# A change to a kernel

A Trainium2 kernel in raw Bass. Each change is traced through the code before it is run; then its result is given, and at the end why.

## The inputs

From the reference program:

~~~python
kernel_name = 'mk_seq_postln_d1_jaxref_r8_f908d2'
_drawn_inputs = setup_inputs
def setup_inputs(seed: int=0):
    np.random.seed(seed)
    _w = jnp.asarray
    def _L0_attn_setup():
        import jax, jax.numpy as jnp
        import numpy as np
        B, S, H, N, D = (2, 256, 128, 16, 64)
        PAD = -30000.0
        key = jax.random.key(seed)
        kx, kqkv, kout, krpe = jax.random.split(key, 4)
        x = jax.random.normal(kx, (B, S, H), jnp.float32)
        qkv = jax.random.normal(kqkv, (H, 3, N, D), jnp.float32) * H ** (-0.5)
        out_w = jax.random.normal(kout, (N, D, H), jnp.float32) * (N * D) ** (-0.5)
        rpe_bias = jax.random.normal(krpe, (N, S), jnp.float32) * 0.02
        return {'x': x, 'qkv': qkv, 'out_w': out_w, 'rpe_bias': rpe_bias}
    _L0_attn_in = _L0_attn_setup()
    def _L0_ffn_setup():
        import jax, jax.numpy as jnp
        import numpy as np
        DIM = 128
        def _reference_tuple_inner(x, W_r, W_k, W_v, mu_r, mu_k):
            B, T, C = x.shape
            x_prev = jnp.concatenate([jnp.zeros((B, 1, C), x.dtype), x[:, :-1, :]], axis=1)
            xr = mu_r * x + (1.0 - mu_r) * x_prev
            xk = mu_k * x + (1.0 - mu_k) * x_prev
            r = jax.nn.sigmoid(jnp.einsum('btc,dc->btd', xr, W_r))
            k = jnp.einsum('btc,dc->btd', xk, W_k)
            k_act = jnp.square(jax.nn.relu(k))
            out = r * jnp.einsum('btc,dc->btd', k_act, W_v)
            new_state = x[:, -1, :]
            return (out, new_state)
        key = jax.random.key(seed)
        ks = jax.random.split(key, 6)
        B, T, C = (8, 256, DIM)
        x = jax.random.normal(ks[0], (B, T, C), dtype=jnp.float32)
        s = 1.0 / np.sqrt(C)
        W_r = jax.random.uniform(ks[1], (C, C), jnp.float32, -s, s)
        W_k = jax.random.uniform(ks[2], (C, C), jnp.float32, -s, s)
        W_v = jax.random.uniform(ks[3], (C, C), jnp.float32, -s, s)
        mu_r = jax.random.uniform(ks[4], (C,), jnp.float32)
        mu_k = jax.random.uniform(ks[5], (C,), jnp.float32)
        return {'x': x, 'W_r': W_r, 'W_k': W_k, 'W_v': W_v, 'mu_r': mu_r, 'mu_k': mu_k}
    _L0_ffn_in = _L0_ffn_setup()
    _d = {'L0_attn_x': _L0_attn_in['x'], 'L0_attn_qkv': _L0_attn_in['qkv'], 'L0_attn_out_w': _L0_attn_in['out_w'], 'L0_attn_rpe_bias': _L0_attn_in['rpe_bias'], 'L0_ffn_W_r': _L0_ffn_in['W_r'], 'L0_ffn_W_k': _L0_ffn_in['W_k'], 'L0_ffn_W_v': _L0_ffn_in['W_v'], 'L0_ffn_mu_r': _L0_ffn_in['mu_r'], 'L0_ffn_mu_k': _L0_ffn_in['mu_k']}
    _x0 = _d['L0_attn_x']
    _d['L0_attn_x'] = jax.random.normal(jax.random.fold_in(jax.random.key(seed), 1), (4, 1024, 128), dtype=_x0.dtype)
    del _x0
    return _d
def setup_inputs(seed=0):
    import zlib
    import numpy as np
    out = dict(_drawn_inputs(seed))
    spreads = {}
    factors = {'L0_attn_rpe_bias': 6.542, 'L0_ffn_W_r': 3.161, 'L0_ffn_mu_r': 6.247}
    for name, (base, spread) in spreads.items():
        noise = np.random.default_rng([zlib.crc32(name.encode()), seed]).standard_normal(out[name].shape)
        drawn = base * np.exp(spread * noise) if base else spread * noise
        out[name] = jnp.asarray(drawn.astype(out[name].dtype))
    for name, factor in factors.items():
        out[name] = (out[name] * factor).astype(out[name].dtype)
    return out
~~~

## The kernel

This version passes the check below. Parts that the changes do not touch are left out, as marked.

~~~python
import concourse.bass as bass
from concourse import mybir
from contextlib import ExitStack
F32 = mybir.dt.float32
F32R = mybir.dt.float32r
ALU = mybir.AluOpType
ACT = mybir.ActivationFunctionType
BATCH, SEQ, C = 4, 1024, 128
HEADS, D, SPAN = 16, 64, 256
P = 128
PAIRS = HEADS // 2
PAIR_STEPS = BATCH * PAIRS
TILES = SEQ // P
GROUP = 4
NEAR = SPAN + P
FAR = SEQ - NEAR
# ... lines 17 to 20 left out
SCALE = -(D ** -0.5)
ROWS = [(h, i) for g in range(TILES // GROUP) for h in range(2) for i in range(GROUP * g, GROUP * g + GROUP)]
NROWS = len(ROWS)
# ... lines 24 to 34 left out
    width = P * (ROWS[r][1] + 1)
# ... lines 36 to 47 left out
PROJ_SLOTS = (2, 3, 5, 7, 10, 14)
NPROJ = len(PROJ_SLOTS)
OUT_PROJ, LN1_RSTD, LN1 = 0, 1, 2
X1_T, SHIFT = 4, 4
RK_PROJ, GATE = 9, 11
# ... lines 53 to 59 stand in the diff
def build(nc, x, qkv, out_w, rpe, w_r, w_k, w_v, mu_r, mu_k, out):
    seq_d = nc.dram_tensor("bias_by_distance", (HEADS, P, 4 * P), F32, kind="Internal").ap()
    toeplitz = bass.AP(seq_d.tensor, P - 1, [[P * 4 * P, HEADS], [4 * P - 1, P], [1, NEAR]])
    mix_d = nc.dram_tensor("mix_transposed", (PAIR_STEPS, P, SEQ), F32, kind="Internal").ap()
    xt_d = nc.dram_tensor("x_transposed", (BATCH, P, SEQ), F32, kind="Internal").ap()
    x_tiles = x.rearrange("b (t p) c -> p (b t) c", p=P)
    x_rows = x.rearrange("b s c -> (b s) c")
    out_rows = out.rearrange("b s c -> (b s) c")
    qkv_pairs = qkv.rearrange("c m (r h) d -> r c m (h d)", h=2)
    wo_pairs = out_w.rearrange("(r h) d c -> (h d) r c", h=2)
    with ExitStack() as ctx:
        def sb(name, shape, dt=F32):
            return ctx.enter_context(nc.sbuf_tensor(name, shape, dt))
        def ps(name, shape):
            return ctx.enter_context(nc.psum_tensor(name, shape, F32))
        def sem(name):
            return ctx.enter_context(nc.semaphore(name))
        ident = sb("ident", [P, P])
        wo = sb("wo", [P, PAIRS, C])
        w_t = sb("w_t", [P, 3, C])
        mu = sb("mu", [P, 4])
# ... lines 81 to 94 stand in the diff
        inv = sb("inv", [P, NROWS])
        pt = [[sb(f"pt{h}{g}", [P, GROUP * (g + 1), GROUP * P]) for g in range(2)] for h in range(2)]
        mix_sb = [sb(f"mix_sb{g}", [P, GROUP * P]) for g in range(2)]
        mix_tile = sb("mix_tile", [P, PAIRS, P])
        x_res = sb("x_res", [P, C])
        y1 = sb("y1", [P, C])
        o_tile = sb("o_tile", [P, C])
        x1 = sb("x1", [P, C])
        x1_t = sb("x1_t", [P, 1 + SEQ])
        shift = sb("shift", [P, 2, P])
        xr_t = sb("xr_t", [P, P])
        xk_t = sb("xk_t", [P, P])
        gate1, k_act, y2 = xr_t, xk_t, y1
        y3, gate = shift[:, 0, :], shift[:, 1, :]
        stats = sb("stats", [P, 2, 6])
# ... lines 110 to 116 stand in the diff
        stats_l = sb("stats_last", [P, 2, TILES, 6])
# ... lines 118 to 124 stand in the diff
        upper = pt[1][0][:, 0:2, :]
        w_raw = pt[1][1][:, 0, 0:3 * C].rearrange("p (a c) -> p a c", a=3)
        seq_sb = x1_t[0:HEADS, 1:1 + 4 * P]
        ps_rows = ps("ps_rows", [P, 2 * SEQ])
        ps_s = [ps_rows[:, SEQ * k:SEQ * k + SEQ] for k in range(2)]
        ps_t = [ps(f"ps_t{k}", [P, 4 * P]) for k in range(2)]
        ps_o = ps("ps_o", [P, GROUP * P])
        ps_m = ps("ps_m", [P, 4 * P])
        s_in_x, s_in_w, s_in_rpe, s_in_mu = sem("in_x"), sem("in_w"), sem("in_rpe"), sem("in_mu")
        s_const = sem("const")
        s_zero = sem("zero")
        s_setup_t = sem("setup_transposed")
        s_xt = sem("xt_copied")
        s_wt = sem("wt_copied")
        s_rpe_t = sem("rpe_t")
        s_seq_mm = sem("seq_matmul")
        s_seq = sem("seq_ready")
# ... lines 142 to 156 stand in the diff
        s_inv = sem("inverted")
        s_norm = sem("normalised")
        s_tr = sem("transposed")
        s_ev = [sem("evacuated_dve"), sem("evacuated_act")]
        s_pv = sem("mixed")
        s_o = sem("mix_evacuated")
        s_mix_d = [sem(f"mix_in_dram{g}") for g in range(2)]
        s_xres, s_mixt = sem("x_res_loaded"), sem("mix_tile_loaded")
        s_e1, s_e4, s_e6, s_e8 = sem("out_projected"), sem("x1_transposed"), sem("rk_projected"), sem("v_projected")
        s_chain = sem("tile_chain")
        s_ln = sem("log_var")
        s_rstd = sem("rstd_ready")
# ... lines 169 to 195 stand in the diff
            if slot + LEAD < NROWS:
                return [(n, slot + LEAD)]
            return [(n + 1, slot + LEAD - NROWS)] if more else []
        block = ctx.enter_context(nc.Block())
        @block.sync
# ... lines 201 to 311 stand in the diff
                             o_l[:, WIDE * P * w:WIDE * P * (w + 1)].rearrange("p (t c) -> p t c", c=C))\
                    .then_inc(last["stored"], 16)
            sp.wait_ge(last["stored"], 16 * TILES // WIDE)
            sp.wait_ge(s_store, 16 * (BATCH - 1) * TILES + 16)
        @block.gpsimd
        def _(pool):
# ... lines 318 to 320 left out
                               pattern=[[-1, P]], channel_multiplier=1).then_inc(s_const, 1)
            pool.memset(upper, 1.0).then_inc(s_const, 1)
# ... lines 323 to 329 stand in the diff
            def normalise(n, r):
                width = P * (ROWS[r][1] + 1)
                pool.wait_ge(s_inv, NROWS * n + r + 1)
# ... lines 333 to 339 stand in the diff
                cols = columns(w)
                pool.wait_ge(last["relu_k"], w + 1)
                nc.gpsimd.tensor_tensor(k_l[:, cols], k_l[:, cols], k_l[:, cols], ALU.mult)\
                    .then_inc(last["k_squared"], 1)
        @block.scalar
        def _(act):
            nc.scalar.preload_act_table_set("natural_log_exp_and_others")
# ... lines 347 to 358 stand in the diff
                if c < 4:
                    which, at = chunk_of(m, c)
                    dst, scale = ((q_hi, SCALE), (k_hi, 1.0))[which]
                    half = slice(512 * at, 512 * at + 512)
# ... lines 363 to 374 stand in the diff
                row = prob[:, r % PSLOTS, 0:width]
                nc.scalar.activation(row, row, ACT.Exp, bias=low[:, r:r + 1], scale=-1.0,
                                     accum_out=total[:, r:r + 1]).then_inc(s_exp, 1)
            def evacuate(n, k):
                r, b0, nb = BANKS[k]
# ... lines 380 to 385 stand in the diff
                                     ACT.Copy).then_inc(s_ev[1], 1)
            def tile_step(n, slot):
                e = n - TILE_LAG
                for which, at in ((0, LN1_RSTD), (1, LN2_RSTD)):
                    if slot == at:
                        act.wait_ge(s_chain, CH * (e + 1) + (3 if which == 0 else 12))
                        nc.scalar.activation(lnv[:, which:which + 1], mv[:, which, 1:2], ACT.Ln,
                                             bias=eps[:, 0:1]).then_inc(s_ln, 1)
                        act.wait_ge(s_ln, 2 * e + which + 1)
                        nc.scalar.activation(rstd[:, which:which + 1], lnv[:, which:which + 1], ACT.Exp,
# ... lines 396 to 404 stand in the diff
                    nc.scalar.activation(k_act[:, :], ps_m[:, P:2 * P], ACT.Relu).then_inc(s_sig, 1)
            copy_x(0)
            for c in range(NPROJ):
# ... lines 408 to 414 stand in the diff
                for slot in range(NROWS):
                    if more and slot in PROJ_SLOTS:
                        project(n + 1, PROJ_SLOTS.index(slot))
                    if tile_too:
                        tile_step(n, slot)
                    for k in range(NBANKS):
                        if BANKS[k][0] == slot and EVACUATOR[k] == "1":
# ... lines 422 to 428 stand in the diff
                nc.scalar.activation(lnv_l[:, which, tiles], mv_l[:, which, tiles, 1], ACT.Ln, bias=eps[:, 0:1])\
                    .then_inc(last[f"ln{which + 1}"], 1)
                act.wait_ge(last[f"ln{which + 1}"], w + 1)
                nc.scalar.activation(rstd_l[:, which, tiles], lnv_l[:, which, tiles], ACT.Exp, scale=-0.5)\
                    .then_inc(last[f"rstd{which + 1}"], 1)
            def copy_x1(w):
                cols = columns(w)
                act.wait_ge(s_chain, CH * ((BATCH - 1) * TILES) + 6)
# ... lines 437 to 464 left out
        def _(dve):
            dve.sem_inc(s_biased, 2)
            dve.sem_inc(s_ev[0], EVACUATED[0])
            dve.sem_inc(s_ev[1], EVACUATED[1])
            dve.sem_inc(s_o, 1)
            dve.sem_inc(s_chain, CH)
            dve.sem_inc(s_store, 16)
            dve.sem_inc(s_mix_d[0], 16)
            dve.sem_inc(s_mix_d[1], 16)
# ... lines 474 to 480 stand in the diff
                dve.wait_ge(s_hi, 4 * m + c + 1)
                which, at = chunk_of(m, c)
                hi, lo, scale = ((q_hi, q_lo, SCALE), (k_hi, k_lo, 1.0))[which]
                half = slice(512 * at, 512 * at + 512)
                nc.vector.scalar_tensor_tensor(out=lo[:, half], in0=proj_bank(m, c), scalar=scale,
                                               in1=hi[:, half].bitcast(F32), op0=ALU.mult, op1=ALU.subtract)\
                    .then_inc(s_lo, 1)
            def bias(n, r):
# ... lines 489 to 502 stand in the diff
                nc.vector.reciprocal(inv[:, r:r + 1], total[:, r:r + 1]).then_inc(s_inv, 1)
            def evacuate(n, k):
                r, b0, nb = BANKS[k]
# ... lines 506 to 511 stand in the diff
            def store_mix(n, g):
                dve.wait_ge(s_pv, 2 * n + g + 3)
                dve.wait_ge(s_mix_d[g], 16 * n + 16)
                nc.vector.tensor_copy(mix_sb[g][:, :], ps_o[:, :]).then_inc(s_o, 1)
            def tile_step(n, slot):
                e = n - TILE_LAG
                def link(ins, k):
                    ins.then_inc(s_chain, 1)
                    dve.wait_ge(s_chain, CH * (e + 1) + k)
                if slot == OUT_PROJ:
                    dve.wait_ge(s_e1, e + 1)
# ... lines 523 to 529 stand in the diff
                    nc.vector.tensor_scalar(x1[:, :], y1[:, :], mv[:, 0, 0:1], rstd[:, 0:1],
# ... lines 531 to 543 stand in the diff
                    dve.wait_ge(s_sig, e + 1)
                    nc.vector.tensor_tensor(k_act[:, :], k_act[:, :], k_act[:, :], ALU.mult)
                    nc.vector.tensor_scalar(gate1[:, :], gate, 1.0, None, ALU.add).then_inc(s_chain, 1)
                if slot == GATE:
                    dve.wait_ge(s_chain, CH * (e + 1) + 7)
                    nc.vector.reciprocal(gate, gate1[:, :]).then_inc(s_chain, 1)
                if slot == V_PROJ:
                    dve.wait_ge(s_e8, e + 1)
                    dve.wait_ge(s_chain, CH * (e + 1) + 8)
# ... lines 553 to 559 stand in the diff
                    dve.wait_ge(s_store, 16 * e + 16)
                    nc.vector.tensor_scalar(o_tile[:, :], y3, mv[:, 1, 0:1], rstd[:, 1:2],
                                            ALU.subtract, ALU.mult).then_inc(s_chain, 1)
# ... lines 563 to 575 left out
            def step(n, prev, tile_too, more):
                for slot in range(NROWS):
                    for row in rows_ahead(n, more, slot):
                        bias(*row)
                    for row in rows_ahead(n, more, slot - 1):
                        invert(*row)
                    if more and slot in PROJ_SLOTS[:4]:
                        project(n + 1, PROJ_SLOTS.index(slot))
# ... lines 584 to 596 stand in the diff
                dve.wait_ge(last["x_loaded"], 16)
                dve.wait_ge(last["out_projected"], w + 1)
                nc.vector.tensor_tensor(y1_l[:, cols], ps_s[0][:, cols], x_cur[:, cols], ALU.add)\
# ... lines 600 to 602 left out
            def norm_stats(which, w, y):
                for t in each(w):
# ... lines 605 to 611 stand in the diff
            def normed(which, w, y, dst, done):
                dve.wait_ge(last[f"rstd{which + 1}"], w + 1)
                for t in each(w):
                    ins = nc.vector.tensor_scalar(dst[:, P * t:P * t + P], y[:, P * t:P * t + P],
                                                  mv_l[:, which, t, 0:1], rstd_l[:, which, t:t + 1],
                                                  ALU.subtract, ALU.mult)
                ins.then_inc(done, 1)
# ... lines 619 to 678 left out
        def _(pe):
# ... lines 680 to 685 left out
            def transpose_x(b):
                pe.wait_ge(s_in_x, 16 if b == 0 else 32)
# ... lines 688 to 694 stand in the diff
            transpose_x(0)
            def wait_chunk(m, c):
                if 0 <= c < 4:
                    pe.wait_ge(s_lo, 4 * m + c + 1)
                else:
                    pe.wait_ge(s_v, 2 * m + (c - 3 if c > 0 else 0))
            def wait_tile(e, matmuls):
                if matmuls in (0, 1):
                    pe.wait_ge(s_chain, CH * (e + matmuls) + (9 if matmuls == 0 else 1))
                elif matmuls == 2:
                    pe.wait_ge(s_x1t, e + 1)
                elif matmuls == 3:
                    pe.wait_ge(s_sig, e + 1)
                else:
# ... lines 709 to 716 stand in the diff
                if tile_too:
# ... lines 718 to 734 stand in the diff
                pe.wait_ge(s_biased, NROWS * n + r + 3 - rows_since(r))
                at, width = score_at(r), P * (i + 1)
                cut = BANK - at % BANK
                for c0, c1 in ((0, min(cut, width)), (cut, width)):
# ... lines 739 to 747 stand in the diff
                for k in (k for k in range(NBANKS) if BANKS[k][0] == r):
# ... lines 749 to 751 left out
                    for b in range(nb):
                        at = P * (b0 + b)
# ... lines 754 to 775 stand in the diff
                    wait_chunk(n + 1, sum(at <= slot for at in PROJ_SLOTS) - 1)
                if slot in TILE_MATMULS:
                    wait_tile(e, TILE_MATMULS.index(slot))
                if slot == OUT_PROJ:
                    pe.wait_ge(s_mixt, 16 * e + 16)
# ... lines 781 to 816 left out
            def step(n, prev, tile_too, more):
                for slot in range(NROWS):
                    for row in rows_ahead(n, more, slot):
                        score(*row)
                    if more and slot in PROJ_SLOTS:
# ... lines 822 to 837 stand in the diff
                pe.wait_ge(s_o, 2 * (PAIR_STEPS - 1) + w + 2)
                for t in range(WIDE):
                    ins = nc.tensor.matmul(ps_s[1][:, P * (WIDE * w + t):P * (WIDE * w + t) + P],
# ... lines 841 to 857 left out
            def project_v(w):
                pe.wait_ge(last["k_squared"], w + 1)
                for t in range(WIDE * w, WIDE * (w + 1)):
                    ins = nc.tensor.matmul(ps_s[1][:, P * t:P * t + P], k_l[:, P * t:P * t + P], w_t[:, 2, :],
# ... lines 862 to 873 stand in the diff
            project_last_pair(1)
            tile_step(PAIR_STEPS, RK_PROJ)
# ... lines 876 to 899 left out
~~~

## The check

Each version is built for the chip and then run in the instruction-level simulator with its race detector on. The run must end, and the outputs must be finite and agree with the reference within bounds. A version can fail by a data race, a semaphore race, a deadlock, NaN or inf, wrong values, a read of memory that it has not written, or a refusal by the build. The simulator fills memory that was never written with NaN and refuses most reads of bytes that still belong to an earlier tile.

## Change 1, to the kernel above

~~~diff
--- before.py
+++ after.py
@@ -53,7 +53,7 @@
 V_PROJ, LN2_RSTD, LN2 = 12, 13, 13
 TILE_MATMULS = (OUT_PROJ, X1_T, RK_PROJ, V_PROJ)
 WIDE = 4
-MIX_FAR = 0
+MIX_FAR = (2, 5)
 MIX_NEAR = 11
 TILE_LAG = PAIRS + 1
 CH = 13
@@ -81,14 +81,11 @@
         eps = sb("eps", [P, 1])
         one = sb("one", [P, 1])
         x_cur = sb("x_cur", [P, SEQ])
-        w_cur = sb("w_cur", [P, 3, P])
+        w_cur = [sb(f"w_cur{a}", [P, 3, P]) for a in range(2)]
         q_hi, q_lo, k_hi, k_lo = (sb(n, [P, SEQ], F32R) for n in ("q_hi", "q_lo", "k_hi", "k_lo"))
-        v_new = sb("v_new", [P, 2, TILES, P])
-        q_st = [sb(f"q_st{h}", [P, SEQ], F32R) for h in range(2)]
-        kh_st = [sb(f"kh_st{h}", [P, SEQ], F32R) for h in range(2)]
-        kl_st = [sb(f"kl_st{h}", [P, SEQ], F32R) for h in range(2)]
-        v_cur = sb("v_cur", [P, TILES, P])
-        table = sb("table", [P, 2, SEQ])
+        v_pair = [sb(f"v_pair{a}", [P, TILES, P]) for a in range(2)]
+        stacks = [sb(f"stacks{a}", [P, 6, SEQ], F32R) for a in range(2)]
+        table = [sb(f"table{a}", [P, 2, SEQ]) for a in range(2)]
         prob = sb("prob", [P, PSLOTS, SEQ])
         low = sb("low", [P, NROWS])
         total = sb("total", [P, NROWS])
@@ -110,7 +107,7 @@
         mv = sb("mv", [P, 2, 2])
         lnv = sb("lnv", [P, 2])
         rstd = sb("rstd", [P, 2])
-        mix_last = sb("mix_last", [P, PAIRS - 1, SEQ])
+        mix_last = [stacks[0][:, k, :].bitcast(F32) for k in range(6)] + [table[0][:, 0, :]]
         x_last = x_cur[:, :].rearrange("p (t c) -> p t c", c=C)
         y1_l, x1_l, shr_l, shk_l, xr_l, xk_l, gate_l, k_l = (prob[:, k, :] for k in range(8))
         y3_l, o_l = shr_l, shk_l
@@ -118,7 +115,7 @@
         mv_l = sb("mv_last", [P, 2, TILES, 2])
         lnv_l = sb("lnv_last", [P, 2, TILES])
         rstd_l = sb("rstd_last", [P, 2, TILES])
-        x_t = mix_last[:, 0:BATCH, :].rearrange("p b s -> p (b s)")
+        x_t = pt[0][1][:, :, :].rearrange("p a s -> p (a s)")
         x_in = prob[:, 0:BATCH, :].rearrange("p a (t c) -> p (a t) c", c=C)
         rpe_in = pt[0][0][0:HEADS, 0, 0:SPAN]
         rpe_t = pt[0][0][:, 1, 0:2 * HEADS].rearrange("p (a n) -> p a n", a=2)
@@ -142,15 +139,15 @@
         s_seq_dram = sem("seq_in_dram")
         s_xt_dram = sem("xt_in_dram")
         s_mu = sem("mu_ready")
-        s_load = sem("pair_loaded")
+        s_w = [sem(f"pair_weights_loaded{a}") for a in range(2)]
+        s_x = sem("x_transposed_loaded")
         s_proj = sem("projected")
         s_hi = sem("hi_ready")
         s_lo = sem("lo_ready")
         s_v = sem("v_ready")
         s_first = [sem(f"first_half{h}") for h in range(2)]
         s_stack = [sem(f"stacked{h}") for h in range(2)]
-        s_table = [sem(f"table{h}") for h in range(2)]
-        s_vcur = sem("v_cur_loaded")
+        s_table = [[sem(f"table{a}{h}") for h in range(2)] for a in range(2)]
         s_score = sem("scored")
         s_biased = sem("biased")
         s_exp = sem("exped")
@@ -169,27 +166,23 @@
         s_x1t = sem("x1_t_ready")
         s_sig = sem("exp_gate")
         s_store = sem("stored")
-        s_own = sem("own_instruction")
         last = {k: sem(f"last_{k}") for k in (
             "x_loaded", "mix_loaded", "out_projected", "pair_projected", "part1", "y1", "stats1", "mv1", "ln1",
             "rstd1", "x1", "x1_transposed", "x1_t", "shifted", "xrk", "rk_projected", "relu_k", "k_squared", "gate", "log_gate",
             "v_projected", "y2", "y3", "stats2", "mv2", "ln2", "rstd2", "out", "stored")}
-        def lone(e):
-            e.sem_inc(s_own, 1)
-        def drive(e, step, before_tiles=lambda: None):
-            step(0, prev=False, tile_too=False, more=True)
-            with e.Fori(1, TILE_LAG) as n:
-                step(n, prev=True, tile_too=False, more=True)
-            before_tiles()
-            with e.Fori(TILE_LAG, PAIR_STEPS - 1) as n:
-                step(n, prev=True, tile_too=True, more=True)
-            step(PAIR_STEPS - 1, prev=True, tile_too=True, more=False)
+        def drive(step):
+            for n in range(PAIR_STEPS):
+                step(n, prev=n > 0, tile_too=n >= TILE_LAG, more=n + 1 < PAIR_STEPS)
         def proj_bank(m, c):
-            if isinstance(m, int) and m == 0:
+            if m == 0:
                 return (ps_m[:, :], ps_o[:, :], ps_s[1][:, 0:512], ps_s[1][:, 512:])[c % 4]
             return ps_m[:, :]
         def chunk_of(m, c):
-            return (c % 2, c // 2) if isinstance(m, int) and m == 0 else (c // 2, c % 2)
+            return (c % 2, c // 2) if m == 0 else (c // 2, c % 2)
+        def q_st(h, n):
+            return stacks[n % 2][:, 3 * h, :]
+        def k_st(h, n, low_part):
+            return stacks[n % 2][:, 3 * h + 1 + low_part, :]
         def columns(w):
             return slice(WIDE * P * w, WIDE * P * (w + 1))
         def rows_ahead(n, more, slot):
@@ -201,111 +194,110 @@
         def _(sp):
             sp.dma_start(x_in[:, 0:TILES, :], x_tiles[:, 0:TILES, :]).then_inc(s_in_x, 16)
             sp.dma_start(rpe_in, rpe).then_inc(s_in_rpe, 16)
-            sp.dma_start(w_cur[:, :, :], qkv_pairs[0, :, :, :]).then_inc(s_load, 16)
+            sp.dma_start(w_cur[0][:, :, :], qkv_pairs[0, :, :, :]).then_inc(s_w[0], 16)
             sp.dma_start(x_in[:, TILES:, :], x_tiles[:, TILES:, :]).then_inc(s_in_x, 16)
-            for n, w in enumerate((w_r, w_k, w_v)):
-                sp.dma_start(w_raw[:, n, :], w).then_inc(s_in_w, 16)
+            for a, w in enumerate((w_r, w_k, w_v)):
+                sp.dma_start(w_raw[:, a, :], w).then_inc(s_in_w, 16)
+            sp.dma_start(w_cur[1][:, :, :], qkv_pairs[1, :, :, :]).then_inc(s_w[1], 16)
             sp.dma_start(wo[:, :, :], wo_pairs).then_inc(s_in_w, 16)
-            for n, m in enumerate((mu_r, mu_k)):
-                sp.dma_start(mu[:, n:n + 1], m.rearrange("(c a) -> c a", a=1)).then_inc(s_in_mu, 16)
-            def stack(h, done, cols=slice(0, SEQ)):
+            for a, m in enumerate((mu_r, mu_k)):
+                sp.dma_start(mu[:, a:a + 1], m.rearrange("(c a) -> c a", a=1)).then_inc(s_in_mu, 16)
+            def stack_q(n, h, done, cols=slice(0, SEQ)):
+                own, dst = slice(D * h, D * h + D), q_st(h, n)
+                sp.dma_start(dst[0:D, cols].bitcast(F32), q_hi[own, cols].bitcast(F32)).then_inc(done, 16)
+                sp.dma_start(dst[D:P, cols].bitcast(F32), q_lo[own, cols].bitcast(F32)).then_inc(done, 16)
+            def stack_k(n, h, done, cols=slice(0, SEQ)):
                 own = slice(D * h, D * h + D)
-                for dst, top, bottom in ((q_st[h], q_hi, q_lo), (kh_st[h], k_hi, k_hi), (kl_st[h], k_lo, k_lo)):
-                    sp.dma_start(dst[0:D, cols].bitcast(F32), top[own, cols].bitcast(F32)).then_inc(done, 16)
-                    sp.dma_start(dst[D:P, cols].bitcast(F32), bottom[own, cols].bitcast(F32)).then_inc(done, 16)
+                for dst, part in ((k_st(h, n, 0), k_hi), (k_st(h, n, 1), k_lo)):
+                    for rows in (slice(0, D), slice(D, P)):
+                        sp.dma_start(dst[rows, cols].bitcast(F32), part[own, cols].bitcast(F32)).then_inc(done, 16)
+            def load_table(n):
+                for h in range(2):
+                    sp.dma_start(table[n % 2][:, h, FAR:], toeplitz[n % PAIRS * 2 + h, :, :])\
+                        .then_inc(s_table[n % 2][h], 16)
+            first, second = slice(0, SEQ // 2), slice(SEQ // 2, SEQ)
             sp.wait_ge(s_lo, 2)
-            stack(0, s_first[0], slice(0, SEQ // 2))
+            stack_q(0, 0, s_first[0], first)
+            stack_k(0, 0, s_first[0], first)
             sp.wait_ge(s_seq, 2)
             copies = seq_sb.unsqueeze(1).broadcast_to([HEADS, P, 4 * P])
             sp.dma_start(seq_d[0:2, :, :], copies[0:2, :, :]).then_inc(s_seq_dram, 16)
-            stack(1, s_first[1], slice(0, SEQ // 2))
+            stack_q(0, 1, s_first[1], first)
+            stack_k(0, 1, s_first[1], first)
             sp.wait_ge(s_seq_dram, 16)
-            sp.wait_ge(s_zero, 1)
+            sp.wait_ge(s_zero, 2)
+            load_table(0)
+            sp.wait_ge(s_lo, 4)
             for h in range(2):
-                sp.dma_start(table[:, h, FAR:], toeplitz[h, :, :]).then_inc(s_table[h], 16)
-            sp.wait_ge(s_proj, NPROJ)
-            sp.sem_inc(s_load, 16)
-            sp.dma_start(w_cur[:, :, :], qkv_pairs[1, :, :, :]).then_inc(s_load, 16)
-            sp.wait_ge(s_lo, 4)
-            stack(0, s_stack[0], slice(SEQ // 2, SEQ))
-            sp.wait_ge(s_v, 2)
-            sp.dma_start(v_cur[:, :, :], v_new[:, 0, :, :]).then_inc(s_vcur, 16)
-            stack(1, s_stack[1], slice(SEQ // 2, SEQ))
+                stack_q(0, h, s_stack[h], second)
+                stack_k(0, h, s_stack[h], second)
+            sp.wait_ge(s_xt, BATCH)
+            sp.dma_start(xt_d.rearrange("b c s -> c b s"), x_t.rearrange("p (b s) -> p b s", b=BATCH))\
+                .then_inc(s_xt_dram, 16)
             sp.dma_start(seq_d[2:, :, :], copies[2:, :, :]).then_inc(s_seq_dram, 16)
-            sp.wait_ge(s_xt, BATCH)
-            sp.dma_start(xt_d.rearrange("b c s -> c b s"), mix_last[:, 0:BATCH, :]).then_inc(s_xt_dram, 16)
             sp.wait_ge(s_seq_dram, 32)
             sp.wait_ge(s_xt_dram, 16)
-            def loads(m):
-                sp.wait_ge(s_proj, NPROJ * m)
-                lone(sp)
-                sp.dma_start(w_cur[:, :, :], qkv_pairs[bass.ds(m % PAIRS, 1), :, :, :]).then_inc(s_load, 16)
-                sp.dma_start(x_cur[:, :], xt_d[bass.ds(m // PAIRS % BATCH, 1), :, :]).then_inc(s_load, 16)
+            def load_weights(m):
+                sp.wait_ge(s_proj, NPROJ * (m - 1))
+                sp.dma_start(w_cur[m % 2][:, :, :], qkv_pairs[m % PAIRS, :, :, :]).then_inc(s_w[m % 2], 16)
+            def load_x_transposed(b):
+                sp.wait_ge(s_proj, NPROJ * PAIRS * b)
+                sp.dma_start(x_cur[:, :], xt_d[b, :, :]).then_inc(s_x, 16)
             def store_mix(n, g):
                 sp.wait_ge(s_o, 2 * n + g + 2)
-                lone(sp)
-                sp.dma_start(mix_d[bass.ds(n, 1), :, GROUP * P * g:GROUP * P * (g + 1)], mix_sb[g][:, :])\
-                    .then_inc(s_mix_d[g], 16)
-            def tile_loads(n, pairs=0):
-                sp.wait_ge(s_chain, CH * (n - TILE_LAG) + 1)
-                lone(sp)
-                sp.dma_start(x_res[:, :], x_rows[bass.ds((n - TILE_LAG) * P, P), :]).then_inc(s_xres, 16)
+                sp.dma_start(mix_d[n, :, GROUP * P * g:GROUP * P * (g + 1)], mix_sb[g][:, :]).then_inc(s_mix_d[g], 16)
+            def tile_loads(e):
+                sp.wait_ge(s_chain, CH * e + 1)
+                sp.dma_start(x_res[:, :], x_rows[e * P:e * P + P, :]).then_inc(s_xres, 16)
                 for g in range(2):
-                    sp.wait_ge(s_mix_d[g], 16 * (pairs or n - 1) + 16)
-                    lone(sp)
+                    sp.wait_ge(s_mix_d[g], 16 * PAIRS * (e // TILES + 1) + 16)
                 tiles = mix_d.rearrange("(b r) d (t s) -> b t d r s", r=PAIRS, s=P)
-                e = n - TILE_LAG
-                sp.dma_start(mix_tile[:, :, :], tiles[bass.ds(e // TILES, 1), bass.ds(e % TILES, 1), :, :, :])\
-                    .then_inc(s_mixt, 16)
+                sp.dma_start(mix_tile[:, :, :], tiles[e // TILES, e % TILES, :, :, :]).then_inc(s_mixt, 16)
+            def tile_store(e):
+                sp.wait_ge(s_chain, CH * e + 2 * CH)
+                sp.dma_start(out_rows[e * P:e * P + P, :], o_tile[:, :]).then_inc(s_store, 16)
             def load_mix_last(first, end):
                 for g in range(2):
                     sp.wait_ge(s_mix_d[g], 16 * (PAIR_STEPS - PAIRS + end) + 16)
-                sp.dma_start(mix_last[:, first:end, :], mix_d[PAIR_STEPS - PAIRS + first:PAIR_STEPS - PAIRS + end, :, :]
-                             .rearrange("r d s -> d r s")).then_inc(last["mix_loaded"], 16)
-            def tile_store(n):
-                sp.wait_ge(s_chain, CH * (n - TILE_LAG) + 2 * CH)
-                lone(sp)
-                sp.dma_start(out_rows[bass.ds((n - TILE_LAG) * P, P), :], o_tile[:, :]).then_inc(s_store, 16)
-            def restack(n, h):
-                rows = NROWS - GROUP * (1 - h)
-                sp.wait_ge(s_score, NROWS * n + rows)
-                stack(h, s_stack[h])
-                sp.wait_ge(s_biased, NROWS * n + rows + 2)
-                lone(sp)
-                sp.dma_start(table[:, h, FAR:],
-                             toeplitz[bass.ds((n + 1) % PAIRS * 2 + h, 1), :, :]).then_inc(s_table[h], 16)
+                for k in range(first, end):
+                    sp.dma_start(mix_last[k], mix_d[PAIR_STEPS - PAIRS + k, :, :]).then_inc(last["mix_loaded"], 16)
             def step(n, prev, tile_too, more):
-                if prev:
-                    sp.wait_ge(s_v, 2 * n + 2)
-                    sp.wait_ge(s_pv, 2 * n + 2)
-                    lone(sp)
-                    sp.dma_start(v_cur[:, :, :], v_new[:, bass.ds(n % 2, 1), :, :]).then_inc(s_vcur, 16)
+                if more and n > 0:
+                    sp.wait_ge(s_biased, NROWS * n + 2)
+                    load_table(n + 1)
+                elif more:
+                    load_table(n + 1)
+                if n + 2 < PAIR_STEPS:
+                    load_weights(n + 2)
                 if more:
-                    sp.wait_ge(s_lo, 4 * n + 8)
-                    lone(sp)
-                    restack(n, 0)
-                if not more:
+                    sp.wait_ge(s_lo, 4 * n + 6)
+                    if n > 0:
+                        sp.wait_ge(s_score, NROWS * n)
+                    for h in range(2):
+                        stack_q(n + 1, h, s_stack[h])
+                else:
+                    sp.wait_ge(s_x, 16 * BATCH)
                     sp.wait_ge(s_proj, NPROJ * PAIR_STEPS)
-                    sp.wait_ge(s_load, 32 * (PAIR_STEPS + 1))
                     sp.dma_start(x_last, x_tiles[:, TILES * (BATCH - 1):, :]).then_inc(last["x_loaded"], 16)
-                    tile_loads(PAIR_STEPS, pairs=PAIR_STEPS - PAIRS)
+                    sp.wait_ge(s_biased, NROWS * n + 2)
                     load_mix_last(0, PAIRS - 2)
                 if prev:
                     store_mix(n - 1, 1)
                 if more:
-                    restack(n, 1)
-                if tile_too and more:
-                    tile_loads(n + 1)
-                if more:
-                    loads(n + 2)
-                else:
+                    sp.wait_ge(s_lo, 4 * n + 8)
+                    for h in range(2):
+                        stack_k(n + 1, h, s_stack[h])
+                if n + 1 >= TILE_LAG:
+                    tile_loads(n + 1 - TILE_LAG)
+                if not more:
                     load_mix_last(PAIRS - 2, PAIRS - 1)
+                store_mix(n, 0) if more else None
+                if (n + 2) % PAIRS == 0 and n + 2 < PAIR_STEPS:
+                    load_x_transposed((n + 2) // PAIRS)
                 if tile_too:
-                    tile_store(n)
-                if more:
-                    store_mix(n, 0)
-            drive(sp, step, before_tiles=lambda: tile_loads(TILE_LAG))
-            tile_store(PAIR_STEPS)
+                    tile_store(n - TILE_LAG)
+            drive(step)
+            tile_store(PAIR_STEPS - TILE_LAG)
             for w in range(TILES // WIDE):
                 sp.wait_ge(last["out"], w + 1)
                 sp.dma_start(out.rearrange("b (t p) c -> b p t c", p=P)[BATCH - 1, :, WIDE * w:WIDE * (w + 1), :],
@@ -323,7 +315,8 @@
             pool.wait_ge(s_const, 3)
             pool.affine_select(out=upper, in_=upper, compare_op=ALU.is_gt, fill=0.0, base=-(NEAR - 1),
                                pattern=[[P, 2], [1, 4 * P]], channel_multiplier=1).then_inc(s_const, 1)
-            pool.memset(table[:, :, 0:FAR], 0.0).then_inc(s_zero, 1)
+            for a in range(2):
+                pool.memset(table[a][:, :, 0:FAR], 0.0).then_inc(s_zero, 1)
             pool.memset(x1_t[:, 0:1], 0.0).then_inc(s_zero, 1)
             pool.memset(eps[:, :], EPS).then_inc(s_zero, 1)
             pool.memset(one[:, :], 1.0).then_inc(s_zero, 1)
@@ -333,7 +326,7 @@
                 row = prob[:, r % PSLOTS, 0:width]
                 nc.gpsimd.tensor_tensor(row, row, inv[:, r:r + 1].broadcast_to([P, width]), ALU.mult)\
                     .then_inc(s_norm, 1)
-            with pool.Fori(0, PAIR_STEPS) as n:
+            for n in range(PAIR_STEPS):
                 for r in range(NROWS):
                     normalise(n, r)
             for w in range(TILES // WIDE):
@@ -347,12 +340,12 @@
             def copy_x(b):
                 act.wait_ge(s_setup_t, b + 1)
                 if b == 0:
-                    act.wait_ge(s_load, 32)
+                    act.wait_ge(s_x, 16)
                 nc.scalar.activation(x_t[:, SEQ * b:SEQ * b + SEQ], ps_s[0], ACT.Copy).then_inc(s_xt, 1)
             def project(m, c):
-                if c == 0 and not (isinstance(m, int) and m == 0):
+                if c == 0 and m > 0:
                     for h in range(2):
-                        if isinstance(m, int):
+                        if m == 1:
                             act.wait_ge(s_first[h], 96)
                         act.wait_ge(s_stack[h], 96 * m)
                 act.wait_ge(s_proj, NPROJ * m + c + 1)
@@ -363,12 +356,10 @@
                     nc.scalar.activation(dst[:, half], proj_bank(m, c), ACT.Copy, scale=scale).then_inc(s_hi, 1)
                 else:
                     half = slice(4 * (c - 4), 4 * (c - 4) + 4)
-                    if c == 4 and not (isinstance(m, int) and m < 2):
-                        act.wait_ge(s_vcur, 16 * m - 16)
-                    lone(act)
-                    nc.scalar.activation(v_new[:, bass.ds(m % 2, 1), half, :],
-                                         proj_bank(m, c).rearrange("p (a t d) -> p a t d", a=1, d=P),
-                                         ACT.Copy).then_inc(s_v, 1)
+                    if c == 4 and m >= 2:
+                        act.wait_ge(s_pv, 2 * m)
+                    nc.scalar.activation(v_pair[m % 2][:, half, :],
+                                         proj_bank(m, c).rearrange("p (t d) -> p t d", d=P), ACT.Copy).then_inc(s_v, 1)
             def exps(n, r):
                 width = P * (ROWS[r][1] + 1)
                 act.wait_ge(s_biased, NROWS * n + r + 3)
@@ -380,6 +371,8 @@
                 h, i = ROWS[r]
                 g = i // GROUP
                 act.wait_ge(s_pv, 2 * n + g + 1)
+                if n == 0 and r == 2 * GROUP:
+                    act.wait_ge(s_xt_dram, 16)
                 act.wait_ge(s_tr, NBANKS * (n + 1) + k + 1)
                 nc.scalar.activation(pt[h][g][:, b0:b0 + nb, P * (i % GROUP):P * (i % GROUP) + P],
                                      ps_t[k % 2][:, 0:nb * P].rearrange("p (b s) -> p b s", s=P),
@@ -396,9 +389,8 @@
                                              scale=-0.5).then_inc(s_rstd, 1)
                 if slot == X1_T:
                     act.wait_ge(s_e4, e + 1)
-                    lone(act)
-                    nc.scalar.activation(x1_t[:, bass.ds(1 + (n - TILE_LAG) % TILES * P, P)], ps_m[:, 0:P], ACT.Copy)\
-                        .then_inc(s_x1t, 1)
+                    at = 1 + e % TILES * P
+                    nc.scalar.activation(x1_t[:, at:at + P], ps_m[:, 0:P], ACT.Copy).then_inc(s_x1t, 1)
                 if slot == RK_PROJ:
                     act.wait_ge(s_e6, e + 1)
                     nc.scalar.activation(gate, ps_m[:, 0:P], ACT.Exp, scale=-1.0)
@@ -408,7 +400,7 @@
                 project(0, c)
                 if c % 2:
                     copy_x(1 + c // 2)
-            act.wait_ge(s_zero, 4)
+            act.wait_ge(s_zero, 5)
             for r in range(LEAD):
                 exps(0, r)
             def step(n, prev, tile_too, more):
@@ -422,7 +414,7 @@
                             evacuate(n, k)
                     for row in rows_ahead(n, more, slot):
                         exps(*row)
-            drive(act, step)
+            drive(step)
             def ln_rstd(which, w):
                 tiles = slice(WIDE * w, WIDE * (w + 1))
                 act.wait_ge(last[f"mv{which + 1}"], w + 1)
@@ -474,7 +466,7 @@
             nc.vector.memset(seq_sb[:, NEAR:], MASKED).then_inc(s_seq, 1)
             dve.wait_ge(s_setup_t, 1)
             for half in (slice(0, SEQ // 2), slice(SEQ // 2, SEQ)):
-                nc.vector.tensor_copy(x_cur[:, half], ps_s[0][:, half]).then_inc(s_load, 8)
+                nc.vector.tensor_copy(x_cur[:, half], ps_s[0][:, half]).then_inc(s_x, 8)
             dve.wait_ge(s_rpe_t, 1)
             nc.vector.tensor_copy(rpe_t, ps_t[0][:, 0:2 * HEADS].rearrange("p (a n) -> p a n", a=2)).then_inc(s_rpe_t, 1)
             def project(m, c):
@@ -489,14 +481,13 @@
                 h, i = ROWS[r]
                 width = P * (i + 1)
                 if i % GROUP == 0:
-                    dve.wait_ge(s_table[h], 16 * n + 16)
+                    dve.wait_ge(s_table[n % 2][h], 16 * (n // 2) + 16)
                 before = (r - PSLOTS) % NROWS
                 dve.wait_ge(s_tr, NBANKS * (n if before > r else n + 1) + sum(b[0] <= before for b in BANKS))
                 dve.wait_ge(s_score, NROWS * n + r + 1)
-                lone(dve)
                 nc.vector.tensor_tensor_reduce(prob[:, r % PSLOTS, 0:width],
                                                ps_rows[:, score_at(r):score_at(r) + width],
-                                               table[:, h, SEQ - width:], 1.0, 3.0e38, ALU.add, ALU.min,
+                                               table[n % 2][:, h, SEQ - width:], 1.0, 3.0e38, ALU.add, ALU.min,
                                                low[:, r:r + 1]).then_inc(s_biased, 1)
             def invert(n, r):
                 dve.wait_ge(s_exp, NROWS * n + r + 1)
@@ -506,6 +497,8 @@
                 h, i = ROWS[r]
                 g = i // GROUP
                 dve.wait_ge(s_pv, 2 * n + g + 1)
+                if n == 0 and r == 2 * GROUP:
+                    dve.wait_ge(s_xt_dram, 16)
                 dve.wait_ge(s_tr, NBANKS * (n + 1) + k + 1)
                 nc.vector.tensor_copy(pt[h][g][:, b0:b0 + nb, P * (i % GROUP):P * (i % GROUP) + P],
                                       ps_t[k % 2][:, 0:nb * P].rearrange("p (b s) -> p b s", s=P)).then_inc(s_ev[0], 1)
@@ -523,7 +516,6 @@
                     dve.wait_ge(s_xres, 16 * e + 16)
                     link(nc.vector.tensor_tensor(y1[:, :], ps_m[:, 0:C], x_res[:, :], ALU.add), 1)
                     link(nc.vector.bn_stats(stats[:, 0, :], y1[:, :]), 2)
-                    lone(dve)
                     nc.vector.bn_aggr(mv[:, 0, :], stats[:, 0, :]).then_inc(s_chain, 1)
                 if slot == LN1:
                     dve.wait_ge(s_rstd, 2 * e + 1)
@@ -531,13 +523,13 @@
                                             ALU.subtract, ALU.mult).then_inc(s_chain, 1)
                 if slot == SHIFT:
                     dve.wait_ge(s_x1t, e + 1)
+                    at = e % TILES * P
                     for a in range(2):
-                        ins = nc.vector.tensor_scalar(shift[:, a, :], x1_t[:, bass.ds((n - TILE_LAG) % TILES * P, P)],
-                                                      mu[:, 2 + a:3 + a], None, ALU.mult)
+                        ins = nc.vector.tensor_scalar(shift[:, a, :], x1_t[:, at:at + P], mu[:, 2 + a:3 + a], None,
+                                                      ALU.mult)
                     link(ins, 5)
                     for a, dst in enumerate((xr_t, xk_t)):
-                        own = x1_t[:, bass.ds(1 + (n - TILE_LAG) % TILES * P, P)]
-                        ins = nc.vector.scalar_tensor_tensor(out=dst[:, :], in0=own, scalar=mu[:, a:a + 1],
+                        ins = nc.vector.scalar_tensor_tensor(out=dst[:, :], in0=x1_t[:, 1 + at:1 + at + P], scalar=mu[:, a:a + 1],
                                                              in1=shift[:, a, :], op0=ALU.mult, op1=ALU.add)
                     ins.then_inc(s_chain, 1)
                 if slot == RK_PROJ:
@@ -553,7 +545,6 @@
                     link(nc.vector.tensor_tensor(y2[:, :], ps_m[:, 0:C], gate, ALU.mult), 9)
                     link(nc.vector.tensor_tensor(y3, y2[:, :], x1[:, :], ALU.add), 10)
                     link(nc.vector.bn_stats(stats[:, 1, :], y3), 11)
-                    lone(dve)
                     nc.vector.bn_aggr(mv[:, 1, :], stats[:, 1, :]).then_inc(s_chain, 1)
                 if slot == LN2:
                     dve.wait_ge(s_rstd, 2 * e + 2)
@@ -584,13 +575,13 @@
                     for k in range(NBANKS):
                         if BANKS[k][0] == slot and EVACUATOR[k] == "0":
                             evacuate(n, k)
-                    if prev and slot == MIX_FAR + TILES:
+                    if prev and slot == MIX_FAR[1] + 1:
                         store_mix(n - 1, 1)
-                    if slot == MIX_NEAR + GROUP:
+                    if slot == MIX_NEAR + 1:
                         store_mix(n, 0)
                     if tile_too:
                         tile_step(n, slot)
-            drive(dve, step)
+            drive(step)
             def add_residual(w):
                 cols = columns(w)
                 dve.wait_ge(s_tr, NBANKS * (PAIR_STEPS + 1))
@@ -605,7 +596,6 @@
                     ins = nc.vector.bn_stats(stats_l[:, which, t, :], y[:, P * t:P * t + P])
                 ins.then_inc(last[f"stats{which + 1}"], 1)
                 dve.wait_ge(last[f"stats{which + 1}"], w + 1)
-                lone(dve)
                 for t in each(w):
                     ins = nc.vector.bn_aggr(mv_l[:, which, t, :], stats_l[:, which, t, :])
                 ins.then_inc(last[f"mv{which + 1}"], 1)
@@ -688,7 +678,7 @@
                 if b > 0:
                     pe.wait_ge(s_xt, b)
                 if b == 1:
-                    pe.wait_ge(s_load, 32)
+                    pe.wait_ge(s_x, 16)
                 for t in range(TILES):
                     ins = nc.tensor.transpose(ps_s[0][:, P * t:P * t + P], x_in[:, TILES * b + t, :], ident[:, :])
                 ins.then_inc(s_setup_t, 1)
@@ -709,8 +699,9 @@
                     pe.wait_ge(s_chain, CH * (e + 1) + 9)
             def project(m, c, tile_too):
                 if c == 0:
-                    pe.wait_ge(s_load, 32 * m + 32)
-                if not (isinstance(m, int) and m == 0):
+                    pe.wait_ge(s_w[m % 2], 16 * (m // 2) + 16)
+                    pe.wait_ge(s_x, 16 * (m // PAIRS) + 16)
+                if m > 0:
                     wait_chunk(m, c - 1)
                 elif c >= 4:
                     wait_chunk(m, c - 4)
@@ -718,17 +709,17 @@
                     wait_tile(m - 1 - TILE_LAG, sum(at < PROJ_SLOTS[c] for at in TILE_MATMULS))
                 if c < 4:
                     which, at = chunk_of(m, c)
-                    ins = nc.tensor.matmul(proj_bank(m, c), w_cur[:, which, :], x_cur[:, 512 * at:512 * at + 512],
+                    ins = nc.tensor.matmul(proj_bank(m, c), w_cur[m % 2][:, which, :], x_cur[:, 512 * at:512 * at + 512],
                                            start=True, stop=True)
                 else:
                     for t in range(4):
                         at = P * (4 * (c - 4) + t)
-                        ins = nc.tensor.matmul(proj_bank(m, c)[:, P * t:P * t + P], x_cur[:, at:at + P], w_cur[:, 2, :],
+                        ins = nc.tensor.matmul(proj_bank(m, c)[:, P * t:P * t + P], x_cur[:, at:at + P], w_cur[m % 2][:, 2, :],
                                                start=True, stop=True)
                 ins.then_inc(s_proj, 1)
             def score(n, r):
                 h, i = ROWS[r]
-                if isinstance(n, int) and n == 0 and i == 0:
+                if n == 0 and i == 0:
                     pe.wait_ge(s_first[h], 96)
                 elif i % GROUP == 0:
                     pe.wait_ge(s_stack[h], 96 * n + 96)
@@ -739,9 +730,10 @@
                     if c0 >= c1:
                         continue
                     c1 = max(c1, c0 + SHORTEST)
-                    for k_st in (kh_st[h], kl_st[h]):
-                        ins = nc.tensor.matmul(ps_rows[:, at + c0:at + c1], q_st[h][:, P * i:P * i + P],
-                                               k_st[:, c0:c1], start=(k_st is kh_st[h]), stop=(k_st is kl_st[h]))
+                    for low_part in range(2):
+                        ins = nc.tensor.matmul(ps_rows[:, at + c0:at + c1], q_st(h, n)[:, P * i:P * i + P],
+                                               k_st(h, n, low_part)[:, c0:c1], start=(low_part == 0),
+                                               stop=(low_part == 1))
                 ins.then_inc(s_score, 1)
             def transpose(n, r):
                 pe.wait_ge(s_norm, NROWS * n + r + 1)
@@ -754,22 +746,21 @@
                         ins = nc.tensor.transpose(ps_t[k % 2][:, P * b:P * b + P], prob[:, r % PSLOTS, at:at + P],
                                                   ident[:, :])
                     ins.then_inc(s_tr, 1)
-            def mix(n, g, j):
-                if j == 0:
-                    if g == 0:
-                        pe.wait_ge(s_vcur, 16 * n + 16)
+            def mix(n, g, first, end):
+                if first == 0:
+                    pe.wait_ge(s_v, 2 * n + 2)
                     for which in range(2):
                         last_bank = max(k for k in range(NBANKS) if ROWS[BANKS[k][0]][1] < GROUP * (g + 1))
                         pe.wait_ge(s_ev[which], EVACUATED[which] * (n + 1) + evacuated(which, last_bank))
                     pe.wait_ge(s_o, 2 * n + g + 1)
-                    lone(pe)
-                last = GROUP * (g + 1) - 1
-                c0 = P * max(0, j - GROUP * g)
-                for h in range(2):
-                    ins = nc.tensor.matmul(ps_o[D * h:D * h + D, c0:], v_cur[:, j, D * h:D * h + D],
-                                           pt[h][g][:, j, c0:], start=(j == 0), stop=(j == last))
-                if j == last:
-                    ins.then_inc(s_pv, 1)
+                final = GROUP * (g + 1) - 1
+                for j in range(first, end):
+                    c0 = P * max(0, j - GROUP * g)
+                    for h in range(2):
+                        ins = nc.tensor.matmul(ps_o[D * h:D * h + D, c0:], v_pair[n % 2][:, j, D * h:D * h + D],
+                                               pt[h][g][:, j, c0:], start=(j == 0), stop=(j == final))
+                    if j == final:
+                        ins.then_inc(s_pv, 1)
             def tile_step(n, slot, more=False):
                 e = n - TILE_LAG
                 if more and slot in TILE_MATMULS:
@@ -822,16 +813,17 @@
                         project(n + 1, PROJ_SLOTS.index(slot), tile_too)
                     if tile_too:
                         tile_step(n, slot, more)
-                    if prev and 0 <= slot - MIX_FAR < TILES:
-                        mix(n - 1, 1, slot - MIX_FAR)
-                    if 0 <= slot - MIX_NEAR < GROUP:
-                        mix(n, 0, slot - MIX_NEAR)
+                    if prev and slot in MIX_FAR:
+                        at = GROUP * MIX_FAR.index(slot)
+                        mix(n - 1, 1, at, at + GROUP)
+                    if slot == MIX_NEAR:
+                        mix(n, 0, 0, GROUP)
                     transpose(n, slot)
-            drive(pe, step)
+            drive(step)
             def out_project(w):
                 for t in range(WIDE * w, WIDE * (w + 1)):
                     for p in range(PAIRS - 1):
-                        ins = nc.tensor.matmul(ps_s[0][:, P * t:P * t + P], mix_last[:, p, P * t:P * t + P],
+                        ins = nc.tensor.matmul(ps_s[0][:, P * t:P * t + P], mix_last[p][:, P * t:P * t + P],
                                                wo[:, p, :], start=(p == 0), stop=(p == PAIRS - 2))
                 ins.then_inc(last["out_projected"], 1)
             def project_last_pair(w):
@@ -862,12 +854,11 @@
                                            start=True, stop=True)
                 ins.then_inc(last["v_projected"], 1)
             tile_step(PAIR_STEPS, OUT_PROJ)
-            pe.wait_ge(last["mix_loaded"], 32)
+            pe.wait_ge(last["mix_loaded"], 16 * (PAIRS - 1))
             pe.wait_ge(s_biased, NROWS * PAIR_STEPS + 2)
             out_project(0)
             project_last_pair(0)
-            for j in range(TILES):
-                mix(PAIR_STEPS - 1, 1, j)
+            mix(PAIR_STEPS - 1, 1, 0, TILES)
             tile_step(PAIR_STEPS, X1_T)
             transpose_x1(0)
             out_project(1)
~~~

### Trace

1. The diff in order.
- `MIX_FAR` becomes (2, 5).
- `w_cur`, `table` and the six stacks become pairs indexed by pair parity. `v_new` and `v_cur` become `v_pair`.
- `mix_last` aliases `stacks[0]` and `table[0]`. `x_t` aliases `pt[0][1]`.
- `s_load` splits into `s_w` and `s_x`. `s_vcur` and `s_own` go, and `s_table` becomes 2x2.
- `drive` unrolls in Python, and every `lone` goes.
- SP is rewritten. Pool adds a memset on `s_zero`.
- ACT and DVE take a new `s_xt_dram` wait and static slices.
- PE waits on `s_w`, `s_x` and `s_v`, and `mix` takes a range of blocks.

2. Space. The old buffers that go take 1536 + 8192 + 24576 + 4096 + 8192 + 28672 = 75264 bytes a partition. The new ones take 3072 + 8192 + 49152 + 16384 = 76800, so growth is 1536. With `prob` at 8 slots the printed tensors come to about 202.7 KB (decimal) against about 212,800 usable. `PSLOTS` is unseen, but at 10 the sum is about 210.9 KB and still fits, and 11 would already have exceeded the limit before the change.

3. Does anything reach `pt[0][1]` while `x_t` lives there? ACT writes it in `copy_x`, and the DMA to `xt_d` reads it after `s_xt` reaches 4. `w_raw`, `upper` and `rpe_t` are in other `pt` tensors. Evacuation into h=0, g=1 starts at r=8, where either engine that handles a bank waits `s_xt_dram` 16 because `r == 2 * GROUP`. What of an engine whose first bank is in r=9? Both banks of r=8 carry the wait, and bank k uses `ps_t[k % 2]`. The reuse wait in `transpose` is in lines left out, but any correct reuse of that bank follows the earlier evacuation. SP issues this DMA before step 0 and needs only setup work, so no cycle forms.

4. Setup counts. `s_zero` now rises table0, table1, x1_t, eps, one. SP waits 2 and ACT 5. DVE's two halves add 8 each to `s_x`, and PE and ACT wait 16 before reusing `ps_s[0]`. `load_table(0)` follows `s_seq_dram` 16 and `load_table(1)` follows 32. Both tables' zeros precede their DMAs.

5. Weights. `load_weights(m)` waits `NPROJ * (m - 1)`. For m=2 that is 6, when project(0), the last reader of `w_cur[0]`, is complete. PE waits `16 * (m // 2) + 16`: 16, 16, 32, 32, and at m=31 256 on `s_w[1]`, whose 16 loads give 256. Each load on one semaphore follows a reader that waited for the one before it, so no wait is met by a mixture.

6. `x_cur`. Loads happen at n = 6, 14, 22 for b = 1, 2, 3, after `s_proj` 48, 96, 144. PE for m=8 waits 32. Is SP stuck at n=6 for project(7)? Its last chunk is in slot 14 of that same step, needing `mix(5, 1)` at slot 5, so it finishes. In step 31 `s_x` 64 and `s_proj` 192 precede the `x_last` DMA.

7. Stacks. `s_first[h]` gets 32 + 64 = 96. Each pair adds 96 to `s_stack[h]`, and scoring pair n waits `96 * n + 96`. For m>0 chunks 0 and 1 are q, so `s_lo` 4n+6 covers q and 4n+8 covers k; for pair 0 the order alternates, and 2 and 4 match the halves. Could stack_q(1) satisfy a wait meant for pair 0? ACT's `project(1, 0)` waits `s_first` 96 and `s_stack` 96 before writing `q_hi`, and stack_q(1) needs `s_lo` 6, which follows it. Overwriting `stacks[(n+1) % 2]` waits `s_score` 16n, every score of pair n-1. At n=0 the buffer is fresh. Both rows of each k part come from the same source, as the removed tuple had it.

8. Tables. `load_table(n+1)` waits `s_biased` 16n+2. The base is 2 from `dve.sem_inc(s_biased, 2)`, so all biases of pair n-1 are done. `bias` waits 16, 16, 32, ..., and at n=31 256 on `s_table[1]`, whose 16 loads reach it.

9. `v_pair`. ACT at m≥2 waits `s_pv` 2m. DVE's `2 * n + g + 3` implies a base of 2, so mix(m-2, 1) leaves 2(m-2)+4 = 2m. That mix is at slot 5 of step m-1 and the ACT write belongs to slot 10. PE waits `s_v` 2n+2, both value chunks of pair n. The alternate buffer serves the pair in progress.

10. Regrouped mix. Slots 2 and 5 give blocks 0–3 and 4–7, with start at j=0 and `s_pv` at j=7. Does anything write `ps_o` between them? Projections with m>0 use `ps_m`, and the g=0 mix is at slot 11. The two heads write partitions 0–63 and 64–127, separate quadrants, so each start clears its own zero region, as the Trainium skill's PSUM page says. DVE copies at slots 6 and 12, and `s_o` becomes 2n+1 and 2n+2. PE's waits 2n for (n-1, 1) and 2n+1 for (n, 0) are met in earlier slots. Evacuating r=8 needs `s_pv` 2n+2, given at slot 5.

11. SP as a cycle? Step n waits `s_o` 2n+1 (DVE slot 6) before stack_k(n+1), which PE needs only for lookahead scores. `s_lo` 4n+8 comes from slot 7. Depending on `LEAD`, left out, a very long lookahead would matter; but rows 5 to 7 of slot order need pair n+1 only for a lead of 9 or more, with `PSLOTS` bounded by 10. The old code also issued its h=1 restack late, after twelve or more scores of the step, so the new issue is no later in the step.

12. Tile loads. n=8 gives e=0: `s_mix_d[g]` 144 is eight stores over a base of 16, and `store_mix(7, 1)` was issued just before. n=16 gives e=8, needing 272: sixteen pairs, (15, 1) likewise issued. n=31 gives e=23, needing 24 pairs. `s_chain` 13e+1 is the first link of tile e-1, which frees `x_res` and `mix_tile`. Stores wait 13e+26, and the last is e=23.

13. Tail aliasing. In step 31 SP waits `s_biased` 498, all biases of pair 30, the last user of `stacks[0]` and `table[0]`; pair 31 uses index 1. The first six loads wait 496, and the seventh waits 512 after `store_mix(30, 1)`. Seven DMAs add 112, equal to `16 * (PAIRS - 1)`. The operands are fp32 views in SBUF, so legal for matmul.

14. Removed `lone` calls. They only raised `s_own`, which no printed line waits on. Many stood before dynamic slices, but some also before `bn_aggr`, `tensor_tensor_reduce` and the matmuls of `mix`, which had constant addresses. Would the builder object to a wait directly before those? The Trainium skill does not say, and no printed line shows a refusal. This stays a residual doubt.

15. Weighing. No counted place yields a race, a stall or a wrong value. The riskiest new access is the `mix_last` load over `stacks[0]` and `table[0]`, closed by `sp.wait_ge(s_biased, NROWS * n + 2)` at n=31. Next is `x_t` in `pt[0][1]`, closed by the `s_xt_dram` wait. The forecast is that the version will pass, with the unseen reason for `lone` as the main risk.

Verdict before the run: it passes the check (chance of passing: 77 in 100).

### Result

The version passed the check. It also gave the right result on a Trainium2 chip.

## Why change 1 passed

A near version failed with a semaphore race:

~~~text
SemaphoreRace: PE (I-10295) waits for semaphore $115 pair_weights_loaded >= 16, which can be met by SP (I-54) (incremented it to 16) and also by SP (I-59) (incremented it to 32): on hardware the wait may pass after either.
~~~

From that version to this one:

~~~diff
--- before.py
+++ after.py
@@ -140,5 +140,5 @@
         s_xt_dram = sem("xt_in_dram")
         s_mu = sem("mu_ready")
-        s_w = sem("pair_weights_loaded")
+        s_w = [sem(f"pair_weights_loaded{a}") for a in range(2)]
         s_x = sem("x_transposed_loaded")
         s_proj = sem("projected")
@@ -148,5 +148,5 @@
         s_first = [sem(f"first_half{h}") for h in range(2)]
         s_stack = [sem(f"stacked{h}") for h in range(2)]
-        s_table = [sem(f"table{h}") for h in range(2)]
+        s_table = [[sem(f"table{a}{h}") for h in range(2)] for a in range(2)]
         s_score = sem("scored")
         s_biased = sem("biased")
@@ -195,9 +195,9 @@
             sp.dma_start(x_in[:, 0:TILES, :], x_tiles[:, 0:TILES, :]).then_inc(s_in_x, 16)
             sp.dma_start(rpe_in, rpe).then_inc(s_in_rpe, 16)
-            sp.dma_start(w_cur[0][:, :, :], qkv_pairs[0, :, :, :]).then_inc(s_w, 16)
+            sp.dma_start(w_cur[0][:, :, :], qkv_pairs[0, :, :, :]).then_inc(s_w[0], 16)
             sp.dma_start(x_in[:, TILES:, :], x_tiles[:, TILES:, :]).then_inc(s_in_x, 16)
             for a, w in enumerate((w_r, w_k, w_v)):
                 sp.dma_start(w_raw[:, a, :], w).then_inc(s_in_w, 16)
-            sp.dma_start(w_cur[1][:, :, :], qkv_pairs[1, :, :, :]).then_inc(s_w, 16)
+            sp.dma_start(w_cur[1][:, :, :], qkv_pairs[1, :, :, :]).then_inc(s_w[1], 16)
             sp.dma_start(wo[:, :, :], wo_pairs).then_inc(s_in_w, 16)
             for a, m in enumerate((mu_r, mu_k)):
@@ -215,5 +215,5 @@
                 for h in range(2):
                     sp.dma_start(table[n % 2][:, h, FAR:], toeplitz[n % PAIRS * 2 + h, :, :])\
-                        .then_inc(s_table[h], 16)
+                        .then_inc(s_table[n % 2][h], 16)
             first, second = slice(0, SEQ // 2), slice(SEQ // 2, SEQ)
             sp.wait_ge(s_lo, 2)
@@ -240,5 +240,5 @@
             def load_weights(m):
                 sp.wait_ge(s_proj, NPROJ * (m - 1))
-                sp.dma_start(w_cur[m % 2][:, :, :], qkv_pairs[m % PAIRS, :, :, :]).then_inc(s_w, 16)
+                sp.dma_start(w_cur[m % 2][:, :, :], qkv_pairs[m % PAIRS, :, :, :]).then_inc(s_w[m % 2], 16)
             def load_x_transposed(b):
                 sp.wait_ge(s_proj, NPROJ * PAIRS * b)
@@ -482,5 +482,5 @@
                 width = P * (i + 1)
                 if i % GROUP == 0:
-                    dve.wait_ge(s_table[h], 16 * n + 16)
+                    dve.wait_ge(s_table[n % 2][h], 16 * (n // 2) + 16)
                 before = (r - PSLOTS) % NROWS
                 dve.wait_ge(s_tr, NBANKS * (n if before > r else n + 1) + sum(b[0] <= before for b in BANKS))
@@ -700,5 +700,5 @@
             def project(m, c, tile_too):
                 if c == 0:
-                    pe.wait_ge(s_w, 16 * m + 16)
+                    pe.wait_ge(s_w[m % 2], 16 * (m // 2) + 16)
                     pe.wait_ge(s_x, 16 * (m // PAIRS) + 16)
                 if m > 0:
~~~

Pair weights are now loaded two ahead, so two loads on one engine can be in flight with no wait between them: `w_cur[0]` and `w_cur[1]` are both issued during setup. The skill's DMA page says such DMAs are unordered in completion, and that two DMAs in flight on one semaphore let a wait pass on a mixture of their increments.

The near version put both on a single `s_w`. Its message shows PE's wait for 16 could be met by SP I-54, taking it to 16, or I-59, taking it to 32; the first two increments of `s_w` come from the two setup loads, which stand five DMAs apart in SP's stream, as 54 and 59 do. So the matmuls of pair 0 could start on weights that had not landed.

This version gives each parity its own semaphore: `pe.wait_ge(s_w[m % 2], 16 * (m // 2) + 16)`. Within a parity, `load_weights(m)` first waits `NPROJ * (m - 1)`, which means pair m-2's projections are done, and those had waited for the earlier load. At m=2 that is 6 and at m=31 it is 180, so only one load per semaphore is ever outstanding.

`s_table` is split the same way. The message names only the weights semaphore; no run shown here tests the table half alone.

The trace in hindsight. The forecast was right. Step 5 decided it: each load on one `s_w` follows a reader that waited for the load before. Step 8 checks the counts of the parity-split `s_table` and the buffer reuse, but does not state the same argument for its semaphores.

Step 2's "202.7 KB" assumed eight `prob` slots and rested on `PSLOTS`, a left-out value; the pass settles that the buffers fit. Step 3 leaned on an unseen reuse wait in `transpose`, and step 11 on the unseen `LEAD`; no race or deadlock was reported. The doubt in step 14 about the removed `lone` calls is settled: the build accepted the version without them.

To carry over. When a load is moved two ahead into alternating buffers, check whether its two DMAs can be in flight on one semaphore; if so, and a wait counts only the first of them, give each buffer its own semaphore, with every new load on it issued after the wait for the previous one or after that load has completed.
